# A change to a kernel

A Trainium2 kernel in raw Bass. Each change is traced through the code before it is run; then its result is given, and at the end why.

## The inputs

From the reference program:

~~~python
kernel_name = 'mk_macaron_d2_jaxref_r8_e247c4'
~~~

The reference program's inputs, by name, type and shape:

~~~text
L0_attn_x: float32 [4, 1024, 128]
L0_attn_router_w: float32 [128, 4]
L0_attn_in_w: float32 [4, 128, 772]
L0_attn_conv_w: float32 [4, 512, 4]
L0_attn_conv_b: float32 [4, 512]
L0_attn_dt_bias: float32 [4, 4]
L0_attn_A_log: float32 [4, 4]
L0_attn_D_skip: float32 [4, 4]
L0_attn_norm_w: float32 [4, 256]
L0_attn_out_w: float32 [4, 256, 128]
L0_ffn_w1s: float32 [128, 512]
L0_ffn_w2s: float32 [128, 512]
L0_ffn_w3s: float32 [512, 128]
L0_ffn_W1: float32 [8, 128, 512]
L0_ffn_W2: float32 [8, 128, 512]
L0_ffn_W3: float32 [8, 512, 128]
L0_ffn_Wg: float32 [128, 8]
L1_attn_w_q: float32 [16, 128]
L1_attn_b_q: float32 [16]
L1_attn_w_k: float32 [16, 128]
L1_attn_b_k: float32 [16]
L1_ffn_W1: float32 [8, 128, 512]
L1_ffn_b1: float32 [8, 512]
L1_ffn_W2: float32 [8, 512, 128]
L1_ffn_b2: float32 [8, 128]
L1_ffn_Wg: float32 [128, 8]
L1_ffn_bg: float32 [8]
~~~

## The kernel

This version passes the check below. Parts that the changes do not touch are left out, as marked.

~~~python
import numpy as np
import concourse.bass as bass
from concourse import mybir
from contextlib import ExitStack
F32 = mybir.dt.float32
BF16 = mybir.dt.bfloat16
I32 = mybir.dt.int32
U32 = mybir.dt.uint32
ALU = mybir.AluOpType
# ... lines 10 to 16 stand in the diff
TOK = BATCH * SEQ
NT = TOK // P
GRP = 4
NG = NT // GRP
NE = 8
FF = 512
FB = FF // P
# ... lines 24 to 27 left out
MEH = ME * MH
NM = ME + MEH
TAPS = 4
# ... lines 31 to 34 left out
        self.sem = ctx.enter_context(nc.semaphore(name))
        self.unit = unit
        self.base = self.lead = lead * unit
    def at(self, n):
        return n * self.unit + self.base
    def close(self, total):
        self.base += total * self.unit
class Bench:
# ... lines 43 to 47 left out
    def scope(self, stack):
        self.stages += 1
        tag = self.stages
        return lambda name, shape, dt=F32: stack.enter_context(self.nc.sbuf_tensor(f"{name}_{tag}", shape, dt))
    def counter(self, name, unit=1, lead=LEAD):
        if name not in self.counters:
            self.counters[name] = Signal(self.nc, self.ctx, name, unit, lead)
            self.new.append(self.counters[name])
        return self.counters[name]
    def settle(self, eng):
        eng.sem_inc(self.counters["settled"].sem, 1)
    def start(self):
        if self.new:
            with self.nc.Block() as block:
                @block.sync
                def _(sp):
                    for s in self.new:
                        if s.lead:
                            sp.sem_inc(s.sem, s.lead)
            self.new = []
def bcast(ap, axis, n):
    shape = list(ap.shape)
    return ap.unsqueeze(axis).to_broadcast(shape[:axis] + [n] + shape[axis:])
# ... lines 71 to 96 left out
def prepare(k, router, nr, loads, keep_rows):
    with ExitStack() as stack:
        back = k.scope(stack)("back", [P, NG, k.pending, GRP, D]) if k.pending else None
        normalised(k, back, router, nr, loads, keep_rows)
def normalised(k, back, router, nr, loads, keep_rows):
# ... lines 102 to 105 left out
    var_ready, rstd_ready, xn_ready = (k.counter(n) for n in ("prep_var_ready", "prep_rstd_ready", "prep_xn_ready"))
    own, pool_own = k.counter("prep_vector_step"), k.counter("prep_pool_step")
    transposed, xt_copied, routed, logits_kept = (
        k.counter(n) for n in ("prep_transposed", "prep_xt_copied", "prep_routed", "prep_logits_kept"))
    stored = k.counter("prep_stored", 16)
    returned = back_counters(k)
    xnT, stat, mv, rstd = k.xnT, k.stat, k.mv, k.rstd
# ... lines 113 to 115 left out
    with nc.Block() as block:
        @block.vector
        def _(dve):
            V = nc.vector
            def statistics(g):
# ... lines 121 to 128 left out
                ins.then_inc(var_ready.sem, 1)
            def normalise(g):
                r = g % 2
                dve.wait_ge(rstd_ready.sem, rstd_ready.at(g + 1))
# ... lines 133 to 136 left out
                ins.then_inc(xn_ready.sem, 1)
# ... lines 138 to 143 left out
        def _(pool):
            for g in range(NG):
                r = g % 2
                pool.wait_ge(var_ready.sem, var_ready.at(g + 1))
                pool.wait_ge(xn_ready.sem, xn_ready.at(g - 1))
                nc.gpsimd.tensor_tensor(rstd[:, r, :], mv[:, r, :, 1], k.eps[:, 0:GRP], ALU.add).then_inc(pool_own.sem, 1)
                pool.wait_ge(pool_own.sem, pool_own.at(g + 1))
                nc.gpsimd.tensor_tensor(rstd[:, r, :], rstd[:, r, :], k.minus_half[:, 0:GRP],
                                        ALU.pow).then_inc(rstd_ready.sem, 1)
        @block.sync
        def _(sp):
            bring_back(k, sp, top, back, returned)
            for dst, src in loads:
                sp.dma_start(dst, src, allow_slow_non_contiguous=True).then_inc(weights_in.sem, 16)
            if keep_rows:
                for g in range(NG):
                    sp.wait_ge(xn_ready.sem, xn_ready.at(g + 1))
                    sp.dma_start(rows[:, g * GRP:(g + 1) * GRP, :], xn[:, g * GRP:(g + 1) * GRP, :]).then_inc(stored.sem, 16)
                sp.wait_ge(stored.sem, stored.at(NG))
            sp.wait_ge(weights_in.sem, weights_in.at(len(loads)))
        @block.tensor
        def _(pe):
            def transpose(g):
                r = g % 2
                pe.wait_ge(xn_ready.sem, xn_ready.at(g + 1))
                pe.wait_ge(xt_copied.sem, xt_copied.at(g - 1))
                for j in range(GRP):
                    ins = nc.tensor.transpose(ps_t[:, r, j * P:(j + 1) * P], xn[:, g * GRP + j, :], k.ident[:, :])
                ins.then_inc(transposed.sem, 1)
            def score(g):
                r = g % 2
                pe.wait_ge(xt_copied.sem, xt_copied.at(g + 1))
                pe.wait_ge(logits_kept.sem, logits_kept.at(g - 1))
                for j in range(GRP):
                    ins = nc.tensor.matmul(ps_r[:, r, j * nr:(j + 1) * nr], xnT[:, (g * GRP + j) * P:(g * GRP + j + 1) * P],
                                           router, start=True, stop=True)
                ins.then_inc(routed.sem, 1)
            for g in range(NG + 1):
                if g < NG:
                    transpose(g)
                if g and nr:
                    score(g - 1)
        @block.scalar
        def _(act):
            def copy(g):
                act.wait_ge(transposed.sem, transposed.at(g + 1))
                nc.scalar.copy(xnT[:, g * GRP * P:(g + 1) * GRP * P], ps_t[:, g % 2, :]).then_inc(xt_copied.sem, 1)
            def keep(g):
                act.wait_ge(routed.sem, routed.at(g + 1))
                nc.scalar.copy(k.logits[:, g * GRP * nr:(g + 1) * GRP * nr], ps_r[:, g % 2, 0:GRP * nr]
                               ).then_inc(logits_kept.sem, 1)
            for g in range(NG + 1):
                if g < NG:
                    copy(g)
                if g and nr:
                    keep(g - 1)
# ... lines 200 to 209 left out
    k.first_added, k.added = k.counter("back_first_added"), k.counter("back_added")
    return [k.counter(f"back_returned{g}", 16) for g in range(NG)]
def bring_back(k, sp, top, back, returned):
# ... lines 213 to 215 left out
    for g in range(NG):
        for c in range(top):
            sp.dma_start(back[:, g, c], kept[:, c, g * GRP:(g + 1) * GRP, :]).then_inc(returned[g].sem, 16)
def take_back(k, dve, g, top, back, returned):
    if not top:
        return
    V = k.nc.vector
    dve.wait_ge(returned[g].sem, returned[g].at(top))
    if top == 1:
        xg = k.x[:, g * GRP * D:(g + 1) * GRP * D]
        V.scalar_tensor_tensor(xg, back[:, g, 0].rearrange("p j d -> p (j d)"), 0.5, xg,
                               ALU.mult, ALU.add).then_inc(k.added.sem, 1)
        dve.wait_ge(k.added.sem, k.added.at(g + 1))
# ... lines 229 to 237 left out
    ins.then_inc(k.added.sem, 1)
    dve.wait_ge(k.added.sem, k.added.at(g + 1))
# ... lines 240 to 247 left out
    V, eq, sel = k.nc.vector, k.by_expert[4], k.by_expert[c]
# ... lines 249 to 254 left out
    V, cnt, incl = k.nc.vector, k.rt[2], k.rt[3]
# ... lines 256 to 260 left out
    V = k.nc.vector
# ... lines 262 to 270 left out
    V, r4 = k.nc.vector, k.by_expert[4]
# ... lines 272 to 281 left out
    V = k.nc.vector
# ... lines 283 to 290 left out
def route(k, slots):
# ... lines 292 to 300 left out
    V = nc.vector
# ... lines 302 to 327 left out
        def _(act):
            act.wait_ge(weights.sem, weights.at(1))
            nc.scalar.activation(k.small[:, 0:NT], k.small[:, 0:NT], ACT.Exp).then_inc(expd.sem, 1)
            for n in range(NB):
                match_lanes(k, act, n, slots, top)
        @block.gpsimd
        def _(pool):
            for n in range(NB):
                match_tiles(k, pool, n, slots)
        @block.tensor
        def _(pe):
            pe.wait_ge(marks.sem, marks.at(1))
            nc.tensor.matmul(ps_rank, k.before[:, :], k.marks[:, :], start=True, stop=True)
            nc.tensor.matmul(ps_cnt, k.ones_bf[:, :], k.marks[:, :], start=True, stop=True).then_inc(counted.sem, 1)
            open_table(k, slots)
            for n in range(NB):
                place_tensor(k, pe, n, slots)
# ... lines 345 to 356 left out
    V, r = k.nc.vector, n % 2
# ... lines 358 to 365 left out
def match_lanes(k, act, n, slots, top):
# ... lines 367 to 369 left out
    k.nc.scalar.activation(k.oh_slot[:, r, :, 0:slots], k.match[:, r, :, 0:slots], ACT.Copy,
                           scale=k.lane[:, top - 1:top]).then_inc(k.lanes_put.sem, 1)
# ... lines 372 to 379 left out
    V, table, own = k.nc.vector, k.ps[:, 6, 0:2 * slots], k.place_own
# ... lines 381 to 404 left out
        ins = k.nc.tensor.matmul(k.ps[:, 6, 0:2 * slots], k.oh_lane[:, n % 2, j, :], k.oh_slot[:, n % 2, j, 0:2 * slots],
                                 start=False, stop=False, skip_group_check=True)
    ins.then_inc(k.placed.sem, 1)
def shared(k, shared_loads, expert_loads, slots, early):
    nc = k.nc
    place_counters(k)
    NU = NG * FB
    shared_in, expert_in = k.counter("shared_weights_in", 16), k.counter("expert_weights_in", 16)
    var_ready, rstd_ready, xn_ready = (k.counter(n) for n in ("prep_var_ready", "prep_rstd_ready", "prep_xn_ready"))
    own, pool_own = k.counter("prep_vector_step"), k.counter("prep_pool_step")
    transposed, xt_copied, routed, logits_kept = (
        k.counter(n) for n in ("prep_transposed", "prep_xt_copied", "prep_routed", "prep_logits_kept"))
    stored = k.counter("prep_stored", 16)
    route_own, marks, counted = (k.counter(f"route_{n}") for n in ("vector_step", "marks_ready", "counted"))
    up, acted, ready, down_done, added = (k.counter(f"shared_{n}") for n in ("up", "acted", "inner_ready", "down", "added"))
    gathered = [k.counter(f"slot_gathered{r}", 16, lead=0) for r in range(early)]
    w12, w3 = k.w12[:, NE, :], k.w3[:, NE]
    h1, h2, py = k.ps[:, 0:2, :], k.ps[:, 2:4, :], k.ps[:, 4:6, :]
# ... lines 423 to 425 left out
    stat, mv, rstd, x, xn, xnT = k.stat, k.mv, k.rstd, k.x, k.xn, k.xnT
    rows = k.xn_rows.rearrange("(p t) d -> p t d", t=NT)
    TURN = {0: 1, 1: 2, 2: 3, 3: 4, 4: 5, 6: 6, 8: 7}
# ... lines 429 to 432 left out
    with nc.Block() as block:
        @block.vector
        def _(dve):
# ... lines 436 to 446 left out
            def normalise(g):
# ... lines 448 to 453 left out
                ins.then_inc(xn_ready.sem, 1)
# ... lines 455 to 461 left out
            def add(g):
                dve.wait_ge(down_done.sem, down_done.at(g + 1))
                xg = x[:, g * GRP * D:(g + 1) * GRP * D]
                V.scalar_tensor_tensor(xg, py[:, g % 2, :], 0.5, xg, ALU.mult, ALU.add).then_inc(added.sem, 1)
# ... lines 466 to 502 left out
            dve.wait_ge(added.sem, added.at(NG))
            k.route_steps = do.n
        @block.gpsimd
        def _(pool):
            for g in range(NG):
                r = g % 2
                pool.wait_ge(var_ready.sem, var_ready.at(g + 1))
                pool.wait_ge(xn_ready.sem, xn_ready.at(g - 1))
                nc.gpsimd.tensor_tensor(rstd[:, r, :], mv[:, r, :, 1], k.eps[:, 0:GRP], ALU.add).then_inc(pool_own.sem, 1)
                pool.wait_ge(pool_own.sem, pool_own.at(g + 1))
                nc.gpsimd.tensor_tensor(rstd[:, r, :], rstd[:, r, :], k.minus_half[:, 0:GRP],
                                        ALU.pow).then_inc(rstd_ready.sem, 1)
            for n in range(NG):
                match_tiles(k, pool, n, slots)
            pool.wait_ge(stored.sem, stored.at(NG))
            pool.wait_ge(k.place_own.sem, k.place_own.at(5))
            for s in range(early):
                nc.gpsimd.indirect_dma_start(k.rows_in[:, s, :], None, k.xn_rows[:, :],
                                             bass.IndirectOffsetOnAxis(ap=k.slot_token[:, s:s + 1], axis=0)
                                             ).then_inc(gathered[s].sem, 16)
        @block.sync
        def _(sp):
            for dst, src in shared_loads:
                sp.dma_start(dst, src, allow_slow_non_contiguous=True).then_inc(shared_in.sem, 16)
            for dst, src in expert_loads:
                sp.dma_start(dst, src, allow_slow_non_contiguous=True).then_inc(expert_in.sem, 16)
            for g in range(NG):
                sp.wait_ge(xn_ready.sem, xn_ready.at(g + 1))
                sp.dma_start(rows[:, g * GRP:(g + 1) * GRP, :], xn[:, g * GRP:(g + 1) * GRP, :]).then_inc(stored.sem, 16)
            sp.wait_ge(stored.sem, stored.at(NG))
            sp.wait_ge(expert_in.sem, expert_in.at(len(expert_loads)))
        @block.tensor
        def _(pe):
            def turn(g):
                pe.wait_ge(xn_ready.sem, xn_ready.at(g + 1))
                pe.wait_ge(xt_copied.sem, xt_copied.at(g))
# ... lines 539 to 541 left out
            def score(g):
                pe.wait_ge(xt_copied.sem, xt_copied.at(g + 1))
# ... lines 544 to 548 left out
            def up_block(u):
# ... lines 550 to 552 left out
                if b == 0:
                    pe.wait_ge(xt_copied.sem, xt_copied.at(g + 1))
# ... lines 555 to 559 left out
            def down_group(g):
                r = g % 2
                pe.wait_ge(ready.sem, ready.at((g + 1) * FB))
                pe.wait_ge(added.sem, added.at(g - 1))
# ... lines 564 to 586 left out
        def _(act):
            def copy(g):
                act.wait_ge(transposed.sem, transposed.at(g + 1))
                nc.scalar.copy(xnT[:, g * GRP * P:(g + 1) * GRP * P], ps_t).then_inc(xt_copied.sem, 1)
            def keep(g):
                act.wait_ge(routed.sem, routed.at(g + 1))
                nc.scalar.copy(k.logits[:, g * GRP * NE:(g + 1) * GRP * NE], ps_s).then_inc(logits_kept.sem, 1)
            nc.scalar.activation(k.spare[:, 1:2], k.zero[:, 0:1], ACT.Gelu)
            copy(0)
            for u in range(NU):
                act.wait_ge(up.sem, up.at(u + 1))
                act.wait_ge(ready.sem, ready.at(u - 1))
                nc.scalar.activation(k.gl[:, u % 2, :], h1[:, u % 2, :], ACT.Gelu).then_inc(acted.sem, 1)
                if u in TURN:
                    copy(TURN[u])
                if u in SCORE:
                    keep(SCORE[u])
                if 17 <= u < 25:
                    match_lanes(k, act, u - 17, slots, 1)
# ... lines 606 to 617 left out
def experts(k, top, slots, early=0, by_token=False):
# ... lines 619 to 626 left out
    ps_t, py = k.ps[:, 0:2, 0:P], k.ps[:, 6:8, 0:D]
# ... lines 628 to 642 left out
    with nc.Block() as block:
        @block.gpsimd
        def _(pool):
            def gather(s):
                q = s % AHEAD
                if s >= AHEAD:
                    pool.wait_ge(transposed.sem, transposed.at(s - AHEAD + 1))
                nc.gpsimd.indirect_dma_start(k.rows_in[:, q, :], None, k.xn_rows[:, :],
                                             bass.IndirectOffsetOnAxis(ap=k.slot_token[:, s:s + 1], axis=0)
                                             ).then_inc(gathered[q].sem, 16)
            def scatter(s):
                pool.wait_ge(y_ready.sem, y_ready.at(s + 1))
                nc.gpsimd.indirect_dma_start(kept, bass.IndirectOffsetOnAxis(ap=k.slot_row[:, s:s + 1], axis=0),
                                             k.y[:, s % RING, :], None).then_inc(stored[s % RING].sem, 16)
            for t in range(slots + LEADS):
                if early <= t < slots:
                    gather(t)
                if t >= LEADS and not by_token:
                    scatter(t - LEADS)
            for q in range(RING):
                pool.wait_ge(stored[q].sem, stored[q].at((slots - q + RING - 1) // RING))
        @block.sync
        def _(sp):
            if by_token:
                for s in range(slots):
                    sp.wait_ge(y_ready.sem, y_ready.at(s + 1))
                    sp.dma_start(kept[s * P:(s + 1) * P, :], k.y[:, s % RING, :]).then_inc(stored[s % RING].sem, 16)
        @block.tensor
        def _(pe):
            def turn(s, q, n):
                pe.wait_ge(gathered[q].sem, gathered[q].at(n + 1))
                pe.wait_ge(gT_ready.sem, gT_ready.at(s - 1))
                nc.tensor.transpose(ps_t[:, q % 2, :], k.rows_in[:, q, :], k.ident[:, :]).then_inc(transposed.sem, 1)
# ... lines 676 to 708 left out
        def _(act):
            def weights(s, q, n, e):
                act.wait_ge(up_done.sem, up_done.at(s - 1))
                nc.scalar.copy(k.w_slot[:, q % 2, :], w_up[:, ds(e * wide, wide)]).then_inc(weights_ready.sem, 1)
            def rows(s, q, n):
                act.wait_ge(transposed.sem, transposed.at(s + 1))
                act.wait_ge(up_done.sem, up_done.at(s - 1))
                nc.scalar.copy(k.gT[:, q % 2, :], ps_t[:, q % 2, :]).then_inc(gT_ready.sem, 1)
# ... lines 717 to 720 left out
            def gelu_or_tanh(s, q, n, e):
                act.wait_ge(biased.sem, biased.at(s + 1))
                act.wait_ge(down_done.sem, down_done.at(s - 3))
                with act.If(e % 2 == 0):
                    nc.scalar.activation(k.inner_slot[:, q, :], k.hb[:, q, :], ACT.Gelu).then_inc(act_done.sem, 1)
                with act.Else():
                    nc.scalar.activation(k.inner_slot[:, q, :], k.hb[:, q, :], ACT.Tanh, scale=0.5).then_inc(act_done.sem, 1)
# ... lines 728 to 739 left out
        def _(dve):
            V = nc.vector
            def weights(s, q, n, e):
                dve.wait_ge(up_done.sem, up_done.at(s - 1))
                V.tensor_copy(k.w_slot[:, q % 2, 0:wide], w_up[:, ds(e * wide, wide)]).then_inc(weights_ready.sem, 1)
# ... lines 745 to 749 left out
            def bias(s, q, n, e):
                dve.wait_ge(up_done.sem, up_done.at(s + 1))
                V.tensor_tensor(k.hb[:, q, :].rearrange("p (b t) -> p b t", b=FB),
                                h1[:, q, :].rearrange("p (b t) -> p b t", b=FB),
                                bcast(k.b1[:, ds(e * FB, FB)], 2, P), ALU.add).then_inc(biased.sem, 1)
# ... lines 755 to 773 left out
            def step(at, expert):
# ... lines 775 to 781 left out
                else:
                    if at(1):
                        bias(*at(1), expert(1))
# ... lines 785 to 793 left out
        biased.close(slots)
    for q in range(AHEAD):
        gathered[q].close((slots - q + AHEAD - 1) // AHEAD)
# ... lines 797 to 803 stand in the diff
    ORDER, LAST = (3, 0, 2, 1, 7, 4, 6, 5), (3, 1, 2, 7, 6, 4, 5, 0)
    N = BATCH * QB
    TURN, MIX, KEPT = 2, 3, 4
    HALF = P // 2
    w_turned, w_ready = k.counter("attn_w_turned"), k.counter("attn_w_ready")
    masks, zeros = k.counter("attn_masks"), k.counter("attn_zeros")
    projected, qk_ready = k.counter("attn_projected"), k.counter("attn_qk_ready")
    scored, summed, maxed, expd, turned, pt_ready, mixed, added = (
        k.counter(f"attn_{n}") for n in ("scored", "sum_inverted", "max_ready", "exp_done", "probs_turned",
                                        "probsT_ready", "mixed", "added"))
    own = k.counter("attn_vector_step")
    weights_in, bias_in = k.counter("weights_in", 16), k.counter("attn_bias_in", 16)
    stat_own, pool_own = k.counter("prep_vector_step"), k.counter("prep_pool_step")
# ... lines 817 to 828 stand in the diff
        keep, fill = S("keep", [P, P]), S("fill", [P, P])
        top, nmax, total, inv = S("top", [P, 2]), S("nmax", [P, 2]), S("total", [P, 8]), S("inv", [P, 2])
        shift = S("shift", [P, 2, GRP])
        x, xn, xnT, stat, mv, rstd = k.x, k.xn, k.xnT, k.stat, k.mv, k.rstd
        loads = [(wqk[:, 0, :], w["L1_attn_w_q"]), (wqk[:, 1, :], w["L1_attn_w_k"])]
        biases = [(bqk[0:QK, 0:1], w["L1_attn_b_q"].unsqueeze(1)), (bqk[0:QK, 1:2], w["L1_attn_b_k"].unsqueeze(1))]
        ps_s = [k.ps[:, 2 * r:2 * r + 2, :].rearrange("p b n -> p (b n)") for r in range(2)]
        ps_t = k.ps[:, 4:6, :].rearrange("p b n -> p (b n)")
        ps_o, ps_p = k.ps[:, 6, 0:D], k.ps[:, 7, :]
        def block_of(n):
            b, i = divmod(n, QB)
            q = (LAST if b == BATCH - 1 else ORDER)[i]
            return b, q, b * QB + q
# ... lines 842 to 847 stand in the diff
            if n > 0:
                eng.wait_ge(signal.sem, signal.at(n))
        k.start()
        with nc.Block() as block:
            @block.sync
# ... lines 853 to 858 stand in the diff
                def deviations(g):
                    r = g % 2
                    wait(pool, var_ready, g + 1)
                    wait(pool, xn_ready, g - 1)
                    G.tensor_tensor(rstd[:, r, :], mv[:, r, :, 1], k.eps[:, 0:GRP], ALU.add).then_inc(pool_own.sem, 1)
                    wait(pool, pool_own, g * 3 + 1)
                    G.tensor_tensor(rstd[:, r, :], rstd[:, r, :], k.minus_half[:, 0:GRP], ALU.pow).then_inc(pool_own.sem, 1)
                    wait(pool, pool_own, g * 3 + 2)
                    G.tensor_tensor(shift[:, r, :], rstd[:, r, :], mv[:, r, :, 0], ALU.mult).then_inc(pool_own.sem, 1)
                    wait(pool, pool_own, g * 3 + 3)
                    G.tensor_scalar(shift[:, r, :], shift[:, r, :], -1.0, None, ALU.mult).then_inc(rstd_ready.sem, 1)
                def fetch(g, c):
                    for t in range(g * GRP, (g + 1) * GRP):
                        G.indirect_dma_start(back[:, g, c, t % GRP, :], None, k.y_rows[0:SLOTS2 * P, :],
                                             bass.IndirectOffsetOnAxis(ap=k.pos[:, c * NT + t:c * NT + t + 1], axis=0)
                                             ).then_inc(returned[g].sem, 16)
                G.memset(bqk[:, :], 0.0).then_inc(masks.sem, 1)
                fetch(0, 0)
                fetch(0, 1)
                G.affine_select(out=keep[:, :], in_=k.ones[:, :], compare_op=ALU.is_ge, fill=0.0, base=0,
                                pattern=[[-1, P]], channel_multiplier=1).then_inc(masks.sem, 1)
                wait(pool, masks, 2)
                G.tensor_scalar(fill[:, :], keep[:, :], -1.0, 10000.0 / SCALE, ALU.add, ALU.mult).then_inc(masks.sem, 1)
# ... lines 882 to 893 stand in the diff
                def take(g, c):
                    if c == 0:
                        wait(dve, returned[g], 2 * GRP)
                    else:
                        wait(dve, k.first_added, g + 1)
                    for j in range(GRP):
                        t = g * GRP + j
                        xt = x[:, t * D:(t + 1) * D]
                        ins = V.scalar_tensor_tensor(xt, back[:, g, c, j, :], k.gate[:, c, t:t + 1], xt, ALU.mult, ALU.add)
                    ins.then_inc((k.added if c else k.first_added).sem, 1)
                def statistics(g):
                    r = g % 2
                    wait(dve, k.added, g + 1)
                    wait(dve, xn_ready, g - 1)
                    for j in range(GRP):
                        ins = V.bn_stats(stat[:, r, j, :], x[:, (g * GRP + j) * D:(g * GRP + j + 1) * D])
                    ins.then_inc(stat_own.sem, 1)
                    wait(dve, stat_own, g + 1)
# ... lines 912 to 917 stand in the diff
                    last = ps_s[r][:, q * P:(q + 1) * P]
                    wait(dve, scored, n + 1)
                    if n == 0:
# ... lines 921 to 929 left out
                def add(n):
# ... lines 931 to 936 left out
                    xt = x[:, t * D:(t + 1) * D]
                    V.scalar_tensor_tensor(xt, ps_o, inv[:, r:r + 1], xt, ALU.mult, ALU.add).then_inc(added.sem, 1)
# ... lines 939 to 942 left out
                for n in range(N + MIX + 1):
                    if n > MIX:
                        add(n - MIX - 1)
                    if n < N:
                        maximum(n)
                        if group_behind(FIRST, n) is not None:
                            take(group_behind(FIRST, n), 0)
                        if group_behind(SECOND, n) is not None:
# ... lines 951 to 962 stand in the diff
                def project(g):
# ... lines 964 to 969 stand in the diff
                    if n == 0:
                        wait(pe, zeros, 1)
                    wait(pe, expd, n - 1)
# ... lines 973 to 977 left out
                def turn(n):
# ... lines 979 to 981 left out
                    for c in range(q + 1):
                        ins = nc.tensor.transpose(ps_t[:, c * P:(c + 1) * P], probs[:, n % KEPT, c * P:(c + 1) * P],
                                                  k.ident[:, :])
                    ins.then_inc(turned.sem, 1)
                def mix(n):
                    b, q, _ = block_of(n)
                    wait(pe, pt_ready, n + 1)
                    wait(pe, added, n)
# ... lines 990 to 993 left out
                wait(pe, weights_in, len(loads))
                for i in range(2):
                    ins = nc.tensor.transpose(ps_p[:, i * QK:(i + 1) * QK], wqk[:, i, :], k.ident[0:QK, 0:QK])
                ins.then_inc(w_turned.sem, 1)
# ... lines 998 to 1010 stand in the diff
                        project(group_behind(PROJECT, n))
            @block.scalar
            def _(act):
                A = nc.scalar
                def norm(g):
                    r = g % 2
                    wait(act, rstd_ready, g + 1)
                    for j in range(GRP):
                        t = g * GRP + j
                        ins = A.activation(xn[:, t, :], x[:, t * D:(t + 1) * D], ACT.Identity,
                                           scale=rstd[:, r, j:j + 1], bias=shift[:, r, j:j + 1])
                    ins.then_inc(xn_ready.sem, 1)
                def copy_rows(g):
                    wait(act, transposed, g + 1)
                    A.copy(xnT[:, g * GRP * P:(g + 1) * GRP * P], ps_p).then_inc(xt_copied.sem, 1)
                def put(g):
                    wait(act, projected, g + 1)
                    wait(act, bias_in, len(biases))
# ... lines 1029 to 1034 stand in the diff
                    wait(act, maxed, n + 1)
                    wait(act, turned, n - KEPT + 1)
                    wait(act, added, n - 7)
                    A.activation(probs[:, n % KEPT, 0:width], ps_s[n % 2][:, 0:width], ACT.Exp, scale=SCALE,
                                 bias=nmax[:, n % 2:n % 2 + 1], accum_out=total[:, n % 8:n % 8 + 1]).then_inc(expd.sem, 1)
                def copy(n):
                    _, q, _ = block_of(n)
                    width = (q + 1) * P
                    wait(act, turned, n + 1)
                    wait(act, mixed, n - 1)
                    A.copy(pT[:, n % 2, 0:width], ps_t[:, 0:width]).then_inc(pt_ready.sem, 1)
                for dst, src in loads:
                    act.dma_start(dst, src).then_inc(weights_in.sem, 16)
                wait(act, masks, 1)
                for dst, src in biases:
                    act.dma_start(dst, src, allow_slow_non_contiguous=True).then_inc(bias_in.sem, 16)
                A.activation(wT[:, :, :], k.ones[:, :].rearrange("p (a n) -> p a n", a=2), ACT.Copy, scale=0.0
                             ).then_inc(w_ready.sem, 1)
                wait(act, w_turned, 1)
                wait(act, w_ready, 1)
                A.copy(wT[:, :, 0:QK], ps_p[:, 0:2 * QK].rearrange("p (a n) -> p a n", a=2)).then_inc(w_ready.sem, 1)
# ... lines 1056 to 1063 stand in the diff
                        if group_behind(NORM, n) is not None:
                            norm(group_behind(NORM, n))
                        if group_behind(ROWS, n) is not None:
# ... lines 1067 to 1074 stand in the diff
        w_turned.close(1)
        w_ready.close(2)
        masks.close(3)
        zeros.close(1)
        for s in (projected, qk_ready, stat_own, var_ready, rstd_ready, xn_ready, transposed, xt_copied):
# ... lines 1080 to 1082 left out
        k.added.close(NG)
        for s in returned:
            s.close(2 * GRP)
def mamba(k, w):
    nc = k.nc
    with ExitStack() as stack:
        S = k.scope(stack)
# ... lines 1090 to 1100 left out
        loads = [
# ... lines 1102 to 1116 left out
def mamba_units(k, m, S):
    nc = k.nc
    N = NT * MEH
# ... lines 1120 to 1123 left out
    NU, NB = NP * NJ, CW // P
    NQ = NU // GRP
    OPEN, ZLEAD, CLOSE = 1, 4, 6
# ... lines 1127 to 1142 left out
    consts, own, to_act, acted, a_ready, sums_ready, scaled, weighed, picked = (
# ... lines 1144 to 1169 left out
    def wait(eng, sig, n):
        if n > 0:
            eng.wait_ge(sig.sem, sig.at(n))
# ... lines 1173 to 1180 left out
    FIRST = 2 * EARLY_PIECES - PIECE
    steps = range(FIRST, NU + CLOSE + 1)
    ok = lambda u: 0 <= u < NU
    k.start()
    with nc.Block() as block:
        @block.tensor
        def _(pe):
# ... lines 1188 to 1241 left out
            def turn_unit(u):
                wait(pe, b["y2"], u + 1)
                wait(pe, b["added"], u)
# ... lines 1245 to 1298 left out
        def _(act):
            A = nc.scalar
            def begin(n):
# ... lines 1302 to 1305 left out
                inc(A.activation(cv[:, n % 2, :], piece(n), ACT.Identity, scale=m.cw[:, c, TAPS - 1:TAPS],
                                 bias=m.cb[:, c:c + 1]), a["started"])
# ... lines 1308 to 1342 left out
            wait(act, scaled, 2)
# ... lines 1344 to 1361 left out
            for g in range(NG):
                wait(act, rows_turned, g + 1)
                A.copy(m.rows[:, g * GRP * P:(g + 1) * GRP * P], k.ps[:, 6 + g % 2, :]).then_inc(rows_copied.sem, 1)
# ... lines 1365 to 1391 left out
        def _(dve):
            V = nc.vector
            def tap(n, i):
# ... lines 1395 to 1400 left out
                back = TAPS - 1 - i
# ... lines 1402 to 1444 left out
                inc(V.scalar_tensor_tensor(xt, bankO, gain[:, u // GRP % 2, u % GRP:u % GRP + 1], xt, ALU.mult, ALU.add), b["added"])
# ... lines 1446 to 1529 left out
        def _(pool):
            G = nc.gpsimd
# ... lines 1532 to 1555 left out
            def normalise(n):
# ... lines 1557 to 1560 left out
                wait(pool, b["added"], (n - 1) * GRP)
# ... lines 1562 to 1616 left out
def setup(k, w):
    nc = k.nc
    k.counter("settled")
    loads, made, own = k.counter("setup_loads", 16), k.counter("setup_made"), k.counter("setup_step")
    S = k.sb
    k.x, k.xnT = S("x", [P, NT * D]), S("xnT", [P, TOK])
    k.xn = S("xn", [P, NT, D])
    k.stat, k.mv, k.rstd = S("stat", [P, 2, GRP, 6]), S("mv", [P, 2, GRP, 2]), S("rstd", [P, 2, GRP])
    k.logits = S("logits", [P, NT * NM])
    k.ident, k.ones, k.zero = S("ident", [P, P]), S("ones", [P, P]), S("zero", [P, 1])
    k.ones_bf, k.zeros_bf, k.before = S("ones_bf", [P, P], BF16), S("zeros_bf", [P, 2 * SLOTS2], BF16), S("before", [P, P], BF16)
    k.nobody, k.iota, k.lane, k.tile_of = S("nobody", [P, 2, SLOTS2]), S("iota", [P, P]), S("lane", [P, 2]), S("tile_of", [P, 2 * NT])
    k.falling, k.carry, k.minus_half = S("falling", [P, NE]), S("carry", [P, NE * NT]), S("minus_half", [P, GRP])
    k.mw = S("mw", [P, NM])
    k.spare, k.eps = S("spare", [P, 4]), S("eps", [P, GRP])
# ... lines 1632 to 1642 left out
    k.wg0, k.wg1, k.bg = S("wg0", [P, NE]), S("wg1", [P, NE]), S("bg", [P, NE])
    k.ps = k.ctx.enter_context(nc.psum_tensor("ps", [P, 8, 512], F32))
    k.xn_rows = nc.dram_tensor("xn_rows", [TOK, D], F32, kind="Internal").ap()
# ... lines 1646 to 1655 left out
    with nc.Block() as block:
        @block.sync
        def _(sp):
            for dst, src in copies:
                sp.dma_start(dst, src, allow_slow_non_contiguous=True).then_inc(loads.sem, 16)
            sp.wait_ge(loads.sem, loads.at(len(copies)))
        @block.gpsimd
        def _(pool):
            G = nc.gpsimd
# ... lines 1665 to 1683 left out
        def _(dve):
            V = nc.vector
            do = Chain(dve, own)
            do(V.memset(k.ones_bf[:, :], 1.0))
            do(V.memset(k.zeros_bf[:, :], 0.0))
            do(V.memset(k.carry[:, :], 1.0))
            do(V.memset(k.carry[:, :].rearrange("p (e t) -> p e t", e=NE)[:, :, 0:1], 0.0))
def store(k, S, out):
# ... lines 1692 to 1694 left out
    back = S("back", [P, NG, top, GRP, D])
# ... lines 1696 to 1698 left out
    with nc.Block() as block:
        @block.vector
        def _(dve):
            for g in range(NG):
                take_back(k, dve, g, top, back, returned)
        @block.sync
        def _(sp):
            bring_back(k, sp, top, back, returned)
            for g in range(NG):
                sp.wait_ge(k.added.sem, k.added.at(g + 1))
                sp.dma_start(by_group[:, g], k.x[:, g * GRP * D:(g + 1) * GRP * D].rearrange("p (j d) -> p j d", j=GRP)
                             ).then_inc(out_stored.sem, 16)
            sp.wait_ge(out_stored.sem, out_stored.at(NG))
EARLY = 16
SLOTS1 = (TOK + NE * (P - 1)) // P
SLOTS2 = (2 * TOK + NE * (P - 1)) // P
def macaron(nc, w, out):
# ... lines 1716 to 1726 stand in the diff
    with ExitStack() as stack:
        S = k.scope(stack)
        k.w12, k.w3 = S("w12", [P, NE + 1, 2 * FF]), S("w3", [P, NE + 1, FB, D])
        k.gl, k.inner = S("gl", [P, 2, GRP * P]), S("inner", [P, 2, FB, GRP * P])
        k.rows_in, k.gT, k.w_slot = S("rows_in", [P, 16, D]), S("gT", [P, 2, P]), S("w_slot", [P, 2, 2 * FF])
        k.inner_slot, k.y = S("inner_slot", [P, 4, FF]), S("y", [P, 4, D])
        shared_loads = [
            (k.w12[:, NE, 0:FF], w["L0_ffn_w1s"]),
            (k.w12[:, NE, FF:2 * FF], w["L0_ffn_w2s"]),
            (k.w3[:, NE], w["L0_ffn_w3s"].rearrange("(b p) d -> p b d", p=P)),
        ]
        expert_loads = [
            (k.w12[:, 0:NE, 0:FF], w["L0_ffn_W1"].rearrange("e d f -> d e f")),
            (k.w12[:, 0:NE, FF:2 * FF], w["L0_ffn_W2"].rearrange("e d f -> d e f")),
            (k.w3[:, 0:NE].rearrange("p e b d -> p (e b) d"), w["L0_ffn_W3"].rearrange("e (b p) d -> p (e b) d", p=P)),
# ... lines 1742 to 1775 stand in the diff
        'L1_ffn_W1', 'L1_ffn_b1', 'L1_ffn_W2', 'L1_ffn_b2', 'L1_ffn_Wg', 'L1_ffn_bg']
def kernel(**inputs):
    import numpy as _np
# ... lines 1779 to 1787 left out
    out = nc.dram_tensor("out_x", (BATCH, SEQ, D), _mybir.dt.float32, kind="ExternalOutput").ap()
# ... lines 1789 to 1791 left out
~~~

## The check

Each version is built for the chip and then run in the instruction-level simulator with its race detector on. The run must end, and the outputs must be finite and agree with the reference within bounds. A version can fail by a data race, a semaphore race, a deadlock, NaN or inf, wrong values, a read of memory that it has not written, or a refusal by the build. The simulator fills memory that was never written with NaN and refuses most reads of bytes that still belong to an earlier tile.

## Change 1, to the kernel above

~~~diff
--- before.py
+++ after.py
@@ -10,7 +10,7 @@
 ACT = mybir.ActivationFunctionType
 AX = mybir.AxisListType
 ds = bass.ds
-STAGES = ("ffn0", "mamba", "ffn0", "ffn1", "attn", "ffn1")
+STAGES = ("ffn0", "mamba", "ffn0", "ffn1", "attn and ffn1")
 P = 128
 D = 128
 BATCH, SEQ = 4, 1024
@@ -797,7 +797,7 @@
     for q in range(RING):
         stored[q].close((slots - q + RING - 1) // RING)
     k.pending = top
-def attend(k, w):
+def attend(k, w, expert_loads):
     nc = k.nc
     QB = SEQ // P
     SCALE = float(QK) ** -0.5
@@ -817,12 +817,20 @@
     var_ready, rstd_ready, xn_ready, transposed, xt_copied = (
         k.counter(n) for n in ("prep_var_ready", "prep_rstd_ready", "prep_xn_ready", "prep_transposed", "prep_xt_copied"))
     back_counters(k)
-    returned = [k.counter(f"attn_fetched{g}", 16, lead=0) for g in range(NG)]
+    returned = [k.counter(f"slot_gathered{g}", 16, lead=0) for g in range(NG)]
     assert k.pending == 2
     k.pending = 0
+    expert_in, scaled = k.counter("expert_weights_in", 16), k.counter("attn_weights_scaled")
+    next_stat, next_var, next_pool, next_rstd, next_xn, next_turned, next_copied = (
+        k.counter(f"next_{n}") for n in ("vector_step", "var_ready", "pool_step", "rstd_ready", "xn_ready", "transposed",
+                                         "xt_copied"))
+    next_scored, next_kept, next_stored = k.counter("prep_routed"), k.counter("prep_logits_kept"), k.counter("prep_stored", 16)
+    xn_rows = k.xn_rows.rearrange("(p t) d -> p t d", t=NT)
     with ExitStack() as stack:
         S = k.scope(stack)
         back = S("back", [P, NG, 2, GRP, D])
+        rows2, stat2, mv2 = S("rows2", [P, 2, GRP, D]), S("stat2", [P, 2, GRP, 6]), S("mv2", [P, 2, GRP, 2])
+        rstd2, shift2 = S("rstd2", [P, 2, GRP]), S("shift2", [P, 2, GRP])
         wqk, wT, bqk = S("wqk", [QK, 2, D]), S("wT", [P, 2, HALF]), S("bqk", [P, 2])
         qT, kT = S("qT", [P, TOK]), S("kT", [P, TOK])
         probs, pT = S("probs", [P, KEPT, SEQ]), S("pT", [P, 2, SEQ])
@@ -842,6 +850,10 @@
         FIRST, SECOND, STATISTICS, NORM, ROWS, PROJECT = (
             {4 * g - back[min(g, 3) - 1]: g for g in range(1, NG)}
             for back in ((3, 4, 6), (3, 4, 5), (3, 4, 5), (2, 3, 4), (2, 2, 3), (1, 1, 2)))
+        AGAIN = {4 * g + 7: g for g in range(NG)}
+        NORM2, ROWS2, SCORE2 = ({n + back: g for n, g in AGAIN.items()} for back in (2, 4, 5))
+        END = 4 * NG + 9
+        SCALE2 = 20
         def group_behind(when, n):
             return when.get(n)
         def wait(eng, signal, n):
@@ -853,6 +865,14 @@
             def _(sp):
                 wait(sp, weights_in, len(loads))
                 wait(sp, bias_in, len(biases))
+                wait(sp, added, GRP)
+                for dst, src in expert_loads:
+                    sp.dma_start(dst, src, allow_slow_non_contiguous=True).then_inc(expert_in.sem, 16)
+                for g in range(NG):
+                    wait(sp, next_xn, g + 1)
+                    sp.dma_start(xn_rows[:, g * GRP:(g + 1) * GRP, :], rows2[:, g % 2]).then_inc(next_stored.sem, 16)
+                wait(sp, next_stored, NG)
+                wait(sp, expert_in, len(expert_loads))
             @block.gpsimd
             def _(pool):
                 G = nc.gpsimd
@@ -882,12 +902,27 @@
                 fetch(1, 0)
                 deviations(0)
                 fetch(1, 1)
+                def next_deviations(g):
+                    r = g % 2
+                    wait(pool, next_var, g + 1)
+                    wait(pool, next_xn, g - 1)
+                    G.tensor_tensor(rstd2[:, r, :], mv2[:, r, :, 1], k.eps[:, 0:GRP], ALU.add).then_inc(next_pool.sem, 1)
+                    wait(pool, next_pool, g * 3 + 1)
+                    G.tensor_tensor(rstd2[:, r, :], rstd2[:, r, :], k.minus_half[:, 0:GRP], ALU.pow).then_inc(next_pool.sem, 1)
+                    wait(pool, next_pool, g * 3 + 2)
+                    G.tensor_tensor(shift2[:, r, :], rstd2[:, r, :], mv2[:, r, :, 0], ALU.mult).then_inc(next_pool.sem, 1)
+                    wait(pool, next_pool, g * 3 + 3)
+                    G.tensor_scalar(shift2[:, r, :], shift2[:, r, :], -1.0, None, ALU.mult).then_inc(next_rstd.sem, 1)
                 for g in range(1, NG):
                     if g + 1 < NG:
                         fetch(g + 1, 0)
                     deviations(g)
+                    if g >= 3:
+                        next_deviations(g - 3)
                     if g + 1 < NG:
                         fetch(g + 1, 1)
+                for g in range(NG - 3, NG):
+                    next_deviations(g)
             @block.vector
             def _(dve):
                 V = nc.vector
@@ -912,6 +947,17 @@
                     for j in range(GRP):
                         ins = V.bn_aggr(mv[:, r, j, :], stat[:, r, j, :])
                     ins.then_inc(var_ready.sem, 1)
+                def next_statistics(g):
+                    r = g % 2
+                    wait(dve, added, 4 * g + 4)
+                    wait(dve, next_rstd, g - 1)
+                    for j in range(GRP):
+                        ins = V.bn_stats(stat2[:, r, j, :], x[:, (g * GRP + j) * D:(g * GRP + j + 1) * D])
+                    ins.then_inc(next_stat.sem, 1)
+                    wait(dve, next_stat, g + 1)
+                    for j in range(GRP):
+                        ins = V.bn_aggr(mv2[:, r, j, :], stat2[:, r, j, :])
+                    ins.then_inc(next_var.sem, 1)
                 def maximum(n):
                     _, q, _ = block_of(n)
                     r = n % 2
@@ -951,12 +997,20 @@
                             take(group_behind(SECOND, n), 1)
                         if group_behind(STATISTICS, n) is not None:
                             statistics(group_behind(STATISTICS, n))
+                    if group_behind(AGAIN, n) is not None:
+                        next_statistics(group_behind(AGAIN, n))
+                    if n == SCALE2:
+                        wait(dve, expert_in, len(expert_loads))
+                        for e in range(1, NE, 2):
+                            V.tensor_scalar(k.w2[:, e], k.w2[:, e], 0.5, None, ALU.mult).then_inc(scaled.sem, 1)
                 wait(dve, added, N)
+                wait(dve, scaled, NE // 2)
             @block.tensor
             def _(pe):
                 def rows(g):
                     wait(pe, xn_ready, g + 1)
                     wait(pe, qk_ready, g)
+                    wait(pe, next_kept, g - 3)
                     for j in range(GRP):
                         ins = nc.tensor.transpose(ps_p[:, j * P:(j + 1) * P], xn[:, g * GRP + j, :], k.ident[:, :])
                     ins.then_inc(transposed.sem, 1)
@@ -964,6 +1018,19 @@
                     wait(pe, xt_copied, g + 1)
                     nc.tensor.matmul(ps_p, wT[:, :, :].rearrange("p a n -> p (a n)"),
                                      xnT[:, g * GRP * P:(g + 1) * GRP * P], start=True, stop=True).then_inc(projected.sem, 1)
+                def next_rows(g):
+                    wait(pe, next_xn, g + 1)
+                    wait(pe, qk_ready, min(g + 4, NG))
+                    wait(pe, next_kept, g)
+                    for j in range(GRP):
+                        ins = nc.tensor.transpose(ps_p[:, j * P:(j + 1) * P], rows2[:, g % 2, j, :], k.ident[:, :])
+                    ins.then_inc(next_turned.sem, 1)
+                def next_scores(g):
+                    wait(pe, next_copied, g + 1)
+                    for j in range(GRP):
+                        ins = nc.tensor.matmul(ps_p[:, j * NE:(j + 1) * NE], xnT[:, (g * GRP + j) * P:(g * GRP + j + 1) * P],
+                                               k.wg1[:, :], start=True, stop=True)
+                    ins.then_inc(next_scored.sem, 1)
                 def score(n):
                     b, q, t = block_of(n)
                     wait(pe, qk_ready, 2 * b + (1 if q < GRP else 2))
@@ -998,13 +1065,17 @@
                 wait(pe, w_ready, 2)
                 rows(0)
                 project(0)
-                for n in range(N + MIX):
+                for n in range(END):
                     if n < N:
                         score(n)
                     if 0 <= n - TURN < N:
                         turn(n - TURN)
-                    if n >= MIX:
+                    if 0 <= n - MIX < N:
                         mix(n - MIX)
+                    if group_behind(ROWS2, n) is not None:
+                        next_rows(group_behind(ROWS2, n))
+                    if group_behind(SCORE2, n) is not None:
+                        next_scores(group_behind(SCORE2, n))
                     if n < N and group_behind(ROWS, n) is not None:
                         rows(group_behind(ROWS, n))
                     if n < N and group_behind(PROJECT, n) is not None:
@@ -1029,6 +1100,22 @@
                     cols = slice(g * GRP * P, (g + 1) * GRP * P)
                     A.activation(qT[:, cols], ps_p, ACT.Identity, bias=bqk[:, 0:1])
                     A.activation(kT[0:HALF, cols], ps_p[HALF:, :], ACT.Identity, bias=bqk[0:HALF, 1:2]).then_inc(qk_ready.sem, 1)
+                def next_norm(g):
+                    r = g % 2
+                    wait(act, next_rstd, g + 1)
+                    wait(act, next_stored, g - 1)
+                    wait(act, next_turned, g - 1)
+                    for j in range(GRP):
+                        t = g * GRP + j
+                        ins = A.activation(rows2[:, r, j, :], x[:, t * D:(t + 1) * D], ACT.Identity,
+                                           scale=rstd2[:, r, j:j + 1], bias=shift2[:, r, j:j + 1])
+                    ins.then_inc(next_xn.sem, 1)
+                def next_copy(g):
+                    wait(act, next_turned, g + 1)
+                    A.copy(xnT[:, g * GRP * P:(g + 1) * GRP * P], ps_p).then_inc(next_copied.sem, 1)
+                def next_keep(g):
+                    wait(act, next_scored, g + 1)
+                    A.copy(k.logits[:, g * GRP * NE:(g + 1) * GRP * NE], ps_p[:, 0:GRP * NE]).then_inc(next_kept.sem, 1)
                 def exponential(n):
                     _, q, _ = block_of(n)
                     width = (q + 1) * P
@@ -1056,8 +1143,8 @@
                 norm(0)
                 copy_rows(0)
                 put(0)
-                for n in range(N + TURN):
-                    if n >= TURN:
+                for n in range(END):
+                    if 0 <= n - TURN < N:
                         copy(n - TURN)
                     if n < N:
                         exponential(n)
@@ -1067,8 +1154,19 @@
                             copy_rows(group_behind(ROWS, n))
                         if group_behind(PROJECT, n) is not None:
                             put(group_behind(PROJECT, n))
+                    if group_behind(NORM2, n) is not None:
+                        next_norm(group_behind(NORM2, n))
+                    if group_behind(ROWS2, n) is not None:
+                        next_copy(group_behind(ROWS2, n))
+                    if group_behind(SCORE2, n) is not None:
+                        next_keep(group_behind(SCORE2, n))
         weights_in.close(len(loads))
         bias_in.close(len(biases))
+        expert_in.close(len(expert_loads))
+        scaled.close(NE // 2)
+        for s in (next_stat, next_var, next_rstd, next_xn, next_turned, next_copied, next_scored, next_kept, next_stored):
+            s.close(NG)
+        next_pool.close(3 * NG)
         for s in (scored, summed, maxed, expd, turned, pt_ready, mixed, added):
             s.close(N)
         own.close(3 * N)
@@ -1716,11 +1814,8 @@
     with ExitStack() as ctx:
         k = Bench(nc, ctx)
         setup(k, w)
-        for i, stage in enumerate(STAGES):
-            if stage == "ffn1":
-                ffn1(k, w, by_token=STAGES[i + 1:i + 2] == ("attn",))
-            else:
-                {"ffn0": ffn0, "attn": attend, "mamba": mamba}[stage](k, w)
+        for stage in STAGES:
+            {"ffn0": ffn0, "ffn1": ffn1, "attn and ffn1": attend_and_ffn1, "mamba": mamba}[stage](k, w)
         with ExitStack() as stack:
             store(k, k.scope(stack), out)
 def ffn0(k, w):
@@ -1742,34 +1837,44 @@
         ]
         shared(k, shared_loads, expert_loads, SLOTS1, EARLY)
         experts(k, 1, SLOTS1, EARLY)
-def ffn1(k, w, by_token):
+def ffn1_weights(k, S, w):
+    k.w1, k.w2 = S("w1", [P, NE, FF]), S("w2", [P, NE, FB, D])
+    k.b1, k.b2 = S("b1", [P, NE * FB]), S("b2", [P, NE * D])
+    return [
+        (k.w1[:, :, :], w["L1_ffn_W1"].rearrange("e d f -> d e f")),
+        (k.b2[:, :], w["L1_ffn_b2"].rearrange("e d -> (e d)").unsqueeze(0).to_broadcast([P, NE * D])),
+        (k.w2[:, :].rearrange("p e b d -> p (e b) d"), w["L1_ffn_W2"].rearrange("e (b p) d -> p (e b) d", p=P)),
+        (k.b1[:, :], w["L1_ffn_b1"].rearrange("e (b p) -> p (e b)", p=P)),
+    ]
+def ffn1_passes(k, S, by_token, scale):
     nc = k.nc
+    k.rows_in, k.gT, k.w_slot = S("rows_in", [P, 8, D]), S("gT", [P, 2, P]), S("w_slot", [P, 2, FF])
+    k.inner_slot, k.hb, k.y = S("inner_slot", [P, 4, FF]), S("hb", [P, 4, FF]), S("y", [P, 4, D])
     done = k.counter("router_biased")
+    steps = 1 + (NE // 2 if scale else 0)
+    k.start()
+    with nc.Block() as block:
+        @block.vector
+        def _(dve):
+            l3 = k.logits[:, 0:NT * NE].rearrange("p (t e) -> p t e", e=NE)
+            nc.vector.tensor_tensor(l3, l3, bcast(k.bg[:, :], 1, NT), ALU.add).then_inc(done.sem, 1)
+            if scale:
+                for e in range(1, NE, 2):
+                    nc.vector.tensor_scalar(k.w2[:, e], k.w2[:, e], 0.5, None, ALU.mult).then_inc(done.sem, 1)
+            dve.wait_ge(done.sem, done.at(steps))
+    done.close(steps)
+    route(k, SLOTS2)
+    experts(k, 2, SLOTS2, by_token=by_token)
+def ffn1(k, w):
     with ExitStack() as stack:
         S = k.scope(stack)
-        k.w1, k.w2 = S("w1", [P, NE, FF]), S("w2", [P, NE, FB, D])
-        k.b1, k.b2 = S("b1", [P, NE * FB]), S("b2", [P, NE * D])
-        k.rows_in, k.gT, k.w_slot = S("rows_in", [P, 8, D]), S("gT", [P, 2, P]), S("w_slot", [P, 2, FF])
-        k.inner_slot, k.hb, k.y = S("inner_slot", [P, 4, FF]), S("hb", [P, 4, FF]), S("y", [P, 4, D])
-        loads = [
-            (k.w1[:, :, :], w["L1_ffn_W1"].rearrange("e d f -> d e f")),
-            (k.b2[:, :], w["L1_ffn_b2"].rearrange("e d -> (e d)").unsqueeze(0).to_broadcast([P, NE * D])),
-            (k.w2[:, :].rearrange("p e b d -> p (e b) d"), w["L1_ffn_W2"].rearrange("e (b p) d -> p (e b) d", p=P)),
-            (k.b1[:, :], w["L1_ffn_b1"].rearrange("e (b p) -> p (e b)", p=P)),
-        ]
-        prepare(k, k.wg1[:, :], NE, loads, True)
-        k.start()
-        with nc.Block() as block:
-            @block.vector
-            def _(dve):
-                l3 = k.logits[:, 0:NT * NE].rearrange("p (t e) -> p t e", e=NE)
-                nc.vector.tensor_tensor(l3, l3, bcast(k.bg[:, :], 1, NT), ALU.add).then_inc(done.sem, 1)
-                for e in range(1, NE, 2):
-                    nc.vector.tensor_scalar(k.w2[:, e], k.w2[:, e], 0.5, None, ALU.mult).then_inc(done.sem, 1)
-                dve.wait_ge(done.sem, done.at(1 + NE // 2))
-        done.close(1 + NE // 2)
-        route(k, SLOTS2)
-        experts(k, 2, SLOTS2, by_token=by_token)
+        prepare(k, k.wg1[:, :], NE, ffn1_weights(k, S, w), True)
+        ffn1_passes(k, S, True, True)
+def attend_and_ffn1(k, w):
+    with ExitStack() as stack:
+        S = k.scope(stack)
+        attend(k, w, ffn1_weights(k, S, w))
+        ffn1_passes(k, S, False, False)
 _INS = ['L0_attn_x', 'L0_attn_router_w', 'L0_attn_in_w', 'L0_attn_conv_w', 'L0_attn_conv_b', 'L0_attn_dt_bias',
         'L0_attn_A_log', 'L0_attn_D_skip', 'L0_attn_norm_w', 'L0_attn_out_w', 'L0_ffn_w1s', 'L0_ffn_w2s', 'L0_ffn_w3s',
         'L0_ffn_W1', 'L0_ffn_W2', 'L0_ffn_W3', 'L0_ffn_Wg', 'L1_attn_w_q', 'L1_attn_b_q', 'L1_attn_w_k', 'L1_attn_b_k',
~~~

### Trace

1. Hunks in order.
- `STAGES` fuses "attn" and the last "ffn1".
- `attend` takes `expert_loads`.
- The fetch counters are renamed to `slot_gathered{g}`. New `next_*` counters and `attn_weights_scaled` appear, and `prep_routed`, `prep_logits_kept` and `prep_stored` are reused.
- New SBUF tiles are `rows2`, `stat2`, `mv2`, `rstd2` and `shift2`, each with two slots.
- Tables `AGAIN`, `NORM2`, `ROWS2`, `SCORE2` and constants `END`=41, `SCALE2`=20 are added.
- sync loads the expert weights and stores `rows2` to `xn_rows`.
- gpsimd gains `next_deviations`; vector gains `next_statistics` and the `w2` scaling.
- tensor gains `next_rows` and `next_scores` in `ps_p` (bank 7); scalar gains `next_norm`, `next_copy` and `next_keep`.
- Closes are added for the new counters.
- `ffn1` is split into weights and passes.

2. Do the renamed counters collide? `returned[g]` has unit 16 and lead 0, as `shared` creates `slot_gathered`. `experts` ends with `gathered[q].close(...)`, and `attend` ends with `s.close(2 * GRP)` after 8 fetches per group. `take(g, 0)` waits for all 8, so no partial count is read. The bases stay consistent.

3. Are weights and scaling ordered? `w1`, `w2`, `b1` and `b2` are allocated before `attend` and loaded by sync after `added` reaches 4. Vector at n=20 waits for `expert_in` at all 4 loads, then scales `w2[:, e]` for e=1,3,5,7 and finally waits for `scaled` at 4. `ffn1_passes` with `scale=False` has steps=1 and one increment. The first ffn1 has `by_token=True, scale=True`, matching the old call. The weights close cleanly.

4. Bank 7. `next_rows(0)` at n=11 waits for `qk_ready` at 4; `put(3)` comes at n=10. `next_scores(0)` at n=12 waits for `next_copied` 1. `rows(4)` at n=13 waits for `next_kept` 1, and `project(4)` comes at n=14. `next_rows(1)` at n=15 waits for `qk_ready` 5. At the end, `next_rows(7)` is at 39 and `next_scores(7)` at 40, both inside `range(END)`. Each reuse of `ps_p` in the loop follows a scalar read by a wait on `next_kept`, `next_copied`, `qk_ready` or `xt_copied`. `xnT` group g is overwritten only after `project(g + 3)` was consumed.

5. Deadlock through gpsimd? `next_deviations(0)` follows `deviations(3)` and needs `next_statistics(0)` at vector n=7; `statistics(3)` is at 12-5=7, earlier in that trip. `fetch(4, 1)` follows it, and `take(4, 0)` comes at n=10, so vector reaches n=7 without needing it. `next_deviations(1)` needs vector n=11, where `statistics(4)` also lies, and `take(5, 0)` is at 14. `next_deviations(4)` follows `deviations(7)`, both from n=23. The remaining three run in the tail. No cycle is seen.

6. Reuse of `rows2`. Scalar writes slot g%2 in `next_norm(g)` behind `wait(act, next_stored, g - 1)`. Sync issues `dma_start(xn_rows..., rows2[:, g % 2]).then_inc(next_stored.sem, 16)` behind `wait(sp, next_xn, g + 1)` alone. For g=0 and g=1 no wait on `next_stored` applies, since the wrapper skips counts of 0 or less. So `next_norm(1)` raises `next_xn` to 2 with store 0 possibly in flight, and sync then issues store 1 on the same semaphore.
At g=2 scalar waits for `next_stored` at 1, that is 16 above its base, meaning store 0 has read slot 0. Can other increments meet that wait? The Trainium skill's DMA page says a DMA's 16 increments come from engines that finish independently, and that with two DMAs in flight on one semaphore the later one's early increments can fill the count. It also says two DMAs on one queue are not ordered in completion. Nothing waits for store 0 before store 1 is issued. `wait(act, next_turned, g - 1)` orders only the PE read, not the DMA.
So the wait at 16 can be met by a mix from stores 0 and 1. Scalar would then overwrite slot 0 while store 0 reads it. g=3 and later repeat the pattern. The old code waited on `stored` only at its total, and `bring_back` gives each group its own `returned[g]`, which avoids this. This is a semaphore race.

7. Does `added` at 4g+4 mean that group g of `x` is final? `add` writes `x` tile t of block n. For batches 0 to 2 `ORDER` starts 3,0,2,1, so the first four blocks are the first group: yes. For batch 3 `LAST` is (3,1,2,7,6,4,5,0). Group 6 is tiles 24 to 27, q=0 to 3; blocks 24 to 27 handle q=3,1,2,7, and q=0 comes at n=31.
`next_statistics(6)` sits at n=31 and waits for `added` at 28. In that vector trip `add(27)` has been issued; `add(31)`, which updates tile 24, comes at n=35. So `bn_stats` reads tile 24 before attention is added. Lines 931 to 936 of `add` are left out, but `block_of` and `xt = x[:, t * D:(t + 1) * D]` show the tile index.

8. Is the read of tile 24 by `next_norm(6)` ordered with `add(31)`? Scalar issues `copy(31)` and then `next_norm(6)` in trip 33. The chain to `add(31)` is `pt_ready` 32, raised by `copy(31)`, then `mix(31)` on tensor at n=34, before `next_rows(6)` at n=35. So `add(31)` does not depend on `next_norm(6)`. In the other direction `next_rstd` 7 comes from `next_statistics(6)`, four trips before `add(31)`. The read and the write of `x` tile 24 are unordered: a data race, with wrong statistics for 128 tokens on every schedule.

9. Remaining places. `xn_rows` readers come after this block, and sync waits for `next_stored` at NG. `k.logits` is rewritten by `next_keep` and read only in `ffn1_passes`. Activation with pointer scale and bias on SBUF is legal for ScalarE. The SBUF total cannot be formed from the printed lines.

10. Weighing. Two independent faults stand. The shared `next_stored` wait is met from `next_norm(2)` at n=17; the `x` tile 24 race lies near n=33, and the wrong values appear only at the end. The earlier one is a wait that increments of two unordered DMAs can meet. The forecast is a semaphore race, with the data race on `x` next in line.

Verdict before the run: it fails with a semaphore race (chance of passing: 3 in 100).

### Result

The version failed with a semaphore race.

~~~text
SemaphoreRace: Activation (I-23419) waits for semaphore $121 prep_stored >= 464, which can be met by SP (I-21463) (incremented it to 464) and also by SP (I-21465) (incremented it to 480): on hardware the wait may pass after either.
~~~

## Trying a fix

Step 6 found it: Activation's `prep_stored >= 464` is the `next_stored` wait in `next_norm`; SP's two stores reach 464 and 480. Each store needs a wait for its predecessor; this takes no semaphore. Steps 7 and 8's `x` fault needs `LAST` to finish group 6 first.

~~~diff
--- before.py
+++ after.py
@@ -802,5 +802,5 @@
     QB = SEQ // P
     SCALE = float(QK) ** -0.5
-    ORDER, LAST = (3, 0, 2, 1, 7, 4, 6, 5), (3, 1, 2, 7, 6, 4, 5, 0)
+    ORDER, LAST = (3, 0, 2, 1, 7, 4, 6, 5), (3, 1, 2, 0, 7, 6, 4, 5)
     N = BATCH * QB
     TURN, MIX, KEPT = 2, 3, 4
@@ -871,4 +871,5 @@
                 for g in range(NG):
                     wait(sp, next_xn, g + 1)
+                    wait(sp, next_stored, g)
                     sp.dma_start(xn_rows[:, g * GRP:(g + 1) * GRP, :], rows2[:, g % 2]).then_inc(next_stored.sem, 16)
                 wait(sp, next_stored, NG)
~~~

Store g is issued only after all increments of the stores before it, so no later store can meet Activation's wait. Sync gains no cycle, because an issued store needs no other engine. With the new `LAST`, blocks 24 to 27 cover tiles 24 to 27, so `added` at 28 makes group 6 final. The SBUF total and left-out lines that may depend on the block order remain the risks; a pass is likely. Chance of passing: 83 in 100.

The patched version passed the check.

The run confirms that, with both edits in place, the race is gone; the patched version was not run on a chip. The added wait cures it, but orders more than needed: stores from different slots of `rows2` no longer overlap. So it is not true that each store needs a wait for its predecessor. With a semaphore for each slot, store g + 2 would be issued behind `next_xn`, which Activation raises only after its wait for store g. The `LAST` hunk was not tested alone. By the printed lines it removes the early read of tile 24, though no run showed that fault.

## Why change 1 failed

The deciding rule is in the message and the Trainium skill's DMA page: engines finish independently, so a later DMA's increments can fill an earlier count unless they are ordered after the counted ones or after the wait. Before the change, the printed waits on `prep_stored` were for the total `NG`, and `xn` has its own tiles per group. By that page a chip could overwrite slot 0 early (not run).

The trace in hindsight. The forecast was right. Step 6 decided it: it took `next_norm(2)`, its wait of one store, and two stores on one semaphore.

Steps 7 and 8 named a second fault that the message does not report. Their arithmetic holds on the printed lines: tile 24 is updated in `add(31)` at n=35, after `next_statistics(6)` at n=31. In the earlier kernel the following ffn1 read `x` in a later `nc.Block()`.

To carry over. When a wait counts fewer than all the increments of a semaphore, check that each increment that it does not count is ordered after the wait or after the increments that it counts. When a consumer moves forward beside its producer, list the blocks finished at its wait, the last batch's order included.
